# A change to a kernel

A Trainium2 kernel in raw Bass. Each change is traced through the code before it is run; then its result is given, and at the end why.

## The inputs

From the reference program:

~~~python
kernel_name = 'mk_audio_tower_d2_tok_audfeat256_r4_098c61'
~~~

The reference program's inputs, by name, type and shape:

~~~text
x: float32 [32, 375, 64]
L0_tok_w: float32 [5, 1, 64]
L0_tok_b: float32 [64]
L0_tok_gamma: float32 [64]
L0_tok_beta: float32 [64]
L0_tok_alpha: float32 [64]
L0_attn_Wq: float32 [64, 256]
L0_attn_Wk: float32 [64, 256]
L0_attn_Wv: float32 [64, 256]
L0_attn_Wo: float32 [256, 64]
L0_attn_bo: float32 [64]
L0_ffn_hl_w: float32 [4, 16, 64]
L0_ffn_hl_b: float32 [4, 16]
L0_ffn_wq: float32 [4, 4, 16, 16]
L0_ffn_wk: float32 [4, 16, 16]
L0_ffn_wv: float32 [4, 16, 16]
L0_ffn_gate_w: float32 [4, 4, 64]
L0_ffn_gate_b: float32 [4, 4]
L0_ffn_ln_g: float32 [16]
L0_ffn_ln_b: float32 [16]
L0_ffn_fc1_w: float32 [16, 16]
L0_ffn_fc1_b: float32 [16]
L0_ffn_fc2_w: float32 [16, 16]
L0_ffn_fc2_b: float32 [16]
L0_ffn_fnorm_g: float32 [16]
L0_ffn_fnorm_b: float32 [16]
L0_ffn_fgate_w: float32 [4, 64]
L1_attn_Wqkv: float32 [192, 64]
L1_attn_bqkv: float32 [192]
L1_attn_Wproj: float32 [64, 64]
L1_attn_bproj: float32 [64]
L1_attn_temperature: float32 [1, 8, 1, 1]
L1_ffn_gamma: float32 [64]
L1_ffn_beta: float32 [64]
L1_ffn_Wr: float32 [64, 8]
L1_ffn_br: float32 [8]
L1_ffn_W1: float32 [8, 64, 128]
L1_ffn_b1: float32 [8, 128]
L1_ffn_W2: float32 [8, 128, 64]
L1_ffn_b2: float32 [8, 64]
~~~

## The kernel

This version passes the check below. Parts that the changes do not touch are left out, as marked.

~~~python
from contextlib import ExitStack
import numpy as np
import concourse.bass as bass
from concourse import mybir
F32 = mybir.dt.float32
BF16 = mybir.dt.bfloat16
U32 = mybir.dt.uint32
ALU = mybir.AluOpType
ACT = mybir.ActivationFunctionType
AX = mybir.AxisListType
B, T_IN, C = 32, 375, 64
TAPS, STRIDE = 5, 2
N = (T_IN + STRIDE - 1) // STRIDE
PAD = ((N - 1) * STRIDE + TAPS - T_IN) // 2
P = N // 2
HALVES = 2
TILES = B * HALVES
TOK_EPS = 1e-3
LN_EPS = 1e-5
LN2_EPS = 1e-8
HEADS, HEAD = 8, 32
NH, NE, D = 4, 4, 16
TH, TD = 8, 8
E, HID = 8, 128
QUAD = 4
MASKED = -1.0e30
TS = float(TD) ** 0.25
TS2, TS4 = TS * TS, TS ** 4
# ... lines 29 to 45 left out
def build(nc, x_pad, weights, out, stages=5, only=False, h_in=None):
    with ExitStack() as ctx:
        def sb(name, shape, dt=F32):
            return ctx.enter_context(nc.sbuf_tensor(name, shape, dt))
        stream = sb("stream", [P, TILES, C])
# ... lines 51 to 56 left out
        def w(name, rows=128):
            a, n = WEIGHTS[name]
            return wsb[0:rows, a:a + n]
# ... lines 60 to 82 left out
def tokenizer(env, x_pad, weights, wsb):
    nc, stream, w = env["nc"], env["stream"], env["w"]
    ident, identb, ones, neg_half = env["ident"], env["identb"], env["ones"], env["neg_half"]
    CH = 4
# ... lines 87 to 90 left out
    with ExitStack() as ctx:
        def sb(name, shape, dt=F32):
            return ctx.enter_context(nc.sbuf_tensor(name, shape, dt))
# ... lines 94 to 103 left out
        rstd = sb("tok_rstd", [P, CH])
# ... lines 105 to 150 left out
        def _(dve):
# ... lines 152 to 163 left out
            for c in range(CHUNKS):
                y = stream[:, c * CT:(c + 1) * CT, :]
                dve.wait_ge(window_in[c % 2], 32 * (c // 2 + 1))
                for k in range(TAPS):
                    taps = w("conv", P)[:, k * C:(k + 1) * C].unsqueeze(1).broadcast_to([P, CT, C])
                    ins = nc.vector.tensor_tensor(prod[k][:], window[c % 2][:, :, k * C:(k + 1) * C], taps,
# ... lines 170 to 220 left out
def need(eng, sem, value):
    if not (isinstance(value, int) and value <= 0):
        eng.wait_ge(sem, value)
# ... lines 224 to 234 left out
def alibi_attention(env):
    nc, stream, w = env["nc"], env["stream"], env["w"]
    ident, identb, ones, neg_half = env["ident"], env["identb"], env["ones"], env["neg_half"]
    U = HEADS // QUAD
    SLOPES = [0.5 ** (h + 1) for h in range(HEADS)]
    with ExitStack() as ctx:
        def sb(name, shape, dt=F32):
            return ctx.enter_context(nc.sbuf_tensor("al_" + name, shape, dt))
        def psum(name, shape, dt=F32):
            return ctx.enter_context(nc.psum_tensor("al_" + name, shape, dt))
        def sem(name):
            return ctx.enter_context(nc.semaphore("al_" + name))
# ... lines 247 to 250 left out
        stats = sb("stats", [P, HALVES, 6])
        moments = sb("moments", [P, HALVES, 2])
        variance = sb("variance", [P, HALVES])
        rstd = sb("rstd", [P, HALVES])
        eps = sb("eps", [P, HALVES])
        xn = sb("xn", [P, HALVES, C])
        xT = sb("xT", [C, N])
        qT = [sb(f"qT{i}", [128, U, N]) for i in range(2)]
# ... lines 259 to 264 left out
        rec = sb("rec", [128, N])
        onT = sb("onT", [128, U, N])
        added = sb("added", [P, HALVES, C])
        S = psum("S", [128, 3, 512])
        PT = psum("PT", [128, 3, 512])
        O = psum("O", [128, 512])
        X = psum("X", [128, 512])
        rel_set, bias_set, masks_set = sem("rel_set"), sem("bias_set"), sem("masks_set")
        stats_ready, rstd_ready, xn_ready = sem("stats_ready"), sem("rstd_ready"), sem("xn_ready")
        var_set, stats_settled = sem("var_set"), sem("stats_settled")
# ... lines 275 to 289 left out
        def _(pe):
# ... lines 291 to 324 left out
            def transpose_probs(b, par, g):
# ... lines 326 to 330 left out
                for k in range(3):
                    for j in (range(2 * k, 2 * k + 2) if k < 2 else range(QUAD)):
                        lo = p[:, 1 + j // 2, (j % 2) * N:(j % 2) * N + P]
# ... lines 334 to 341 left out
            def weigh_values(b, par, g):
# ... lines 343 to 347 left out
                for c in range(2):
                    for s in range(HALVES):
                        for j in range(QUAD):
                            h = QUAD * g + j
                            val = (v[par][:, s, h * HEAD:(h + 1) * HEAD], ones[:, 0:HEAD])[c]
                            if s == 0:
                                dst = O[32 * j:32 * j + 32, c * N:(c + 1) * N]
                                src = pT[:, j // 2, (j % 2) * N:(j % 2) * N + N]
                            else:
                                dst = O[32 * j:32 * j + 32, c * N + P:(c + 1) * N]
# ... lines 358 to 488 left out
        def _(dve):
# ... lines 490 to 506 left out
            def maxima(b, g):
                u = b * U + g
                m = negmax[g % 2]
                for k in range(3):
                    dve.wait_ge(s_full, 3 * u + k + 1)
                    if k == 0:
                        src, dst = S[0:P, 0, 0:2 * N].rearrange("p (j s) -> p j s", j=QUAD), m[:, 0:QUAD]
                    else:
                        src = S[0:P, k, 0:2 * N].rearrange("p (j s) -> p j s", j=2)
                        dst = m[:, QUAD + 2 * k - 2:QUAD + 2 * k]
# ... lines 517 to 555 left out
def expert_attention(env):
    nc, stream, w = env["nc"], env["stream"], env["w"]
# ... lines 558 to 563 left out
    with ExitStack() as ctx:
        def sb(name, shape, dt=F32):
            return ctx.enter_context(nc.sbuf_tensor("ex_" + name, shape, dt))
        def two(name, shape, dt=F32):
            return [sb(f"{name}{i}", shape, dt) for i in range(2)]
        def psum(name, shape):
            return ctx.enter_context(nc.psum_tensor("ex_" + name, shape, F32))
# ... lines 571 to 577 left out
        stats = sb("stats", [P, HALVES, 6])
        moments = sb("moments", [P, HALVES, 2])
        variance = sb("variance", [P, HALVES])
        rstd = sb("rstd", [P, HALVES])
        xn = sb("xn", [P, HALVES, C])
# ... lines 583 to 587 left out
        qT = two("qT", [128, NE, N])
        qTb = two("qTb", [128, NE, N], BF16)
        vals = two("vals", [128, 2, NH, 32])
# ... lines 591 to 594 left out
        rec = sb("rec", [P, HALVES, NE, NH])
# ... lines 596 to 614 left out
        R = psum("R", [128, 3, 512])
        T = psum("T", [128, 3, 512])
        O = psum("O", [128, 512])
        X = psum("X", [128, 512])
# ... lines 619 to 624 left out
        CONSTS = 17
        DEPTH = 6
        block = ctx.enter_context(nc.Block())
        def valid(r):
            return not isinstance(r, int) or 0 <= r < B
        def row_halves(r):
            return stream[:, bass.ds(r * HALVES, HALVES), :]
# ... lines 632 to 659 left out
        def _(pool):
            count = [0]
            def const(ins):
                count[0] += 1
                ins.then_inc(sem["consts"], 1)
                pool.wait_ge(sem["consts"], count[0])
# ... lines 666 to 683 left out
            def rstds(r):
                pool.wait_ge(sem["stats_ready"], r + 1)
                nc.gpsimd.tensor_tensor(variance[:], moments[:, :, 1], eps[:], ALU.add).then_inc(sem["var_set"], 1)
                pool.wait_ge(sem["var_set"], r + 1)
                nc.gpsimd.tensor_tensor(rstd[:], variance[:], neg_half[:, 0:HALVES], ALU.pow)\
                    .then_inc(sem["rstd_ready"], 1)
            def body(t, par):
                u = (par + 0) % 2
                for e in range(NE):
# ... lines 693 to 700 left out
                    if valid(r):
                        p = pT[e % 2]
                        pool.wait_ge(sem["t_used"], 3 * (r * NE + e) + 3)
                        pool.sem_inc(sem["settled"], 1)
# ... lines 705 to 739 left out
        def _(pe):
# ... lines 741 to 790 left out
            def weigh(r, par, e):
# ... lines 792 to 796 left out
                for s in range(2):
                    for j in range(NH):
                        if s == 0:
                            dst, src = O[32 * j:32 * j + 32, 0:N], pT[e % 2][:, j // 2, (j % 2) * N:(j % 2 + 1) * N]
                        else:
                            dst, src = O[32 * j:32 * j + 32, K0:N], pT[e % 2][0:K1, 2, j * K1:(j + 1) * K1]
# ... lines 803 to 805 left out
            def body(t, par):
                rf, ru, rt, rm, rn = t - FRONT, t - UNIT, t - TAIL, t - MLP, t - FIN
                odd = 1 - par
                for e in range(NE):
# ... lines 810 to 812 left out
                    if valid(rf):
                        if e == 0:
                            pe.wait_ge(sem["xn_ready"], rf + 1)
# ... lines 816 to 852 left out
            pe.wait_ge(sem["consts"], CONSTS)
            skewed_loop(pe, body, DEPTH)
        @block.scalar
        def _(act):
            def used(name, dst, rows, cols, func=ACT.Copy, **kw):
                nc.scalar.activation(dst, X[rows, cols], func, **kw).then_inc(sem[name], 1)
# ... lines 859 to 911 left out
            act.wait_ge(sem["consts"], CONSTS)
            skewed_loop(act, body, DEPTH)
        @block.vector
        def _(dve):
# ... lines 916 to 925 left out
            def scale_shift(dst, z, r, gamma, beta, ready):
                link(tt(heads(z), heads(z), r[:].unsqueeze(2).broadcast_to([P, HALVES * NH, D]), ALU.mult))
                link(tt(z[:], z[:], over_halves(gamma), ALU.mult))
                tt(dst[:], z[:], over_halves(beta), ALU.add).then_inc(sem[ready], 1)
            def body(t, par):
                rf, ru, rt, rm, rn, rl = t - FRONT, t - UNIT, t - TAIL, t - MLP, t - FIN, t - LAST
                odd = 1 - par
                for e in range(NE):
                    nr, ne, npar = (ru, e + 1, par) if e < 3 else (rf, 0, odd)
                    if valid(nr):
                        u = nr * NE + ne
                        for k in range(3):
                            dve.wait_ge(sem["r_full"], 3 * u + k + 1)
                            if k == 0:
                                src, dst = R[0:P, 0, 0:4 * P].rearrange("p (j s) -> p j s", j=NH), negmax[ne % 2][:, 0, D::32]
                            else:
                                src = R[0:P, k, 0:2 * N].rearrange("p (j s) -> p j s", j=2)
                                dst = negmax[ne % 2][:, 1, 64 * (k - 1) + D:64 * k:32]
                            red(dst, src, AX.X, ALU.max, negate=True).then_inc(sem["r_used"], 1)
# ... lines 945 to 974 left out
                    if e == 3 and valid(rt):
# ... lines 976 to 979 left out
                        tt(gate[:].rearrange("p h n e -> p (h n) e"), flat,
                           top[:].unsqueeze(2).broadcast_to([P, HALVES * NH, NE]), ALU.mult).then_inc(sem["gs_ready"], 1)
# ... lines 982 to 984 left out
                    if e == 0 and valid(t):
                        for h in range(HALVES):
                            last = nc.vector.bn_stats(stats[:, h, :], stream[:, t * HALVES + h, :])
                        last.then_inc(sem["stats_set"], 1)
                        dve.wait_ge(sem["stats_set"], t + 1)
                        dve.sem_inc(sem["aggregate"], 1)
# ... lines 991 to 993 left out
                    if valid(nr):
                        dve.wait_ge(sem["m_full"], u + 1)
                        tt(qm[ne % 2][:], X[:, 0:N], qT[npar][:, ne, :], ALU.add).then_inc(sem["m_used"], 1)
                    if e == 2 and valid(t):
# ... lines 998 to 1002 left out
                        last.then_inc(sem["xn_ready"], 1)
# ... lines 1004 to 1008 left out
                    if e in (1, 2) and valid(rt):
# ... lines 1010 to 1015 left out
                        tt(outs[:, h], pick[:, :, 0:C].rearrange("p e (n d) -> p e n d", n=NH),
                           rec[:, h].unsqueeze(3).broadcast_to([P, NE, NH, D]), ALU.mult).then_inc(sem[name + "_used"], 1)
# ... lines 1018 to 1032 left out
            dve.wait_ge(sem["consts"], CONSTS)
            skewed_loop(dve, body, DEPTH, steps, 2 * STEPS)
def residual_rows(env, residual):
    nc, stream, w, ident, neg_half = env["nc"], env["stream"], env["w"], env["ident"], env["neg_half"]
    with ExitStack() as ctx:
        def sb(name, shape, dt=F32):
            return ctx.enter_context(nc.sbuf_tensor("re_" + name, shape, dt))
        ROWS = NH * HALVES
        stats = sb("stats", [P, ROWS, 6])
        moments = sb("moments", [P, ROWS, 2])
        eps = sb("eps", [P, ROWS])
        rstd = sb("rstd", [P, ROWS])
        xn = sb("xn", [P, ROWS, C])
        xT = sb("xT", [C, ROWS, P])
        XT = ctx.enter_context(nc.psum_tensor("re_XT", [128, 2, 512], F32))
        SX = ctx.enter_context(nc.psum_tensor("re_SX", [128, 512], F32))
        stats_set, moments_ready, var_set, rstd_ready, xn_ready, xT_full, xT_ready, sx_full, stored = [
            ctx.enter_context(nc.semaphore("re_" + n)) for n in
            "stats_set moments_ready var_set rstd_ready xn_ready xT_full xT_ready sx_full stored".split()]
        ctx.callback(clear_semaphores, nc, [stats_set, moments_ready, var_set, rstd_ready, xn_ready, xT_full, xT_ready,
# ... lines 1053 to 1055 left out
        def _(dve):
            for i in range(ROWS):
                nc.vector.bn_stats(stats[:, i, :], stream[:, i, :]).then_inc(stats_set, 1)
            dve.wait_ge(stats_set, ROWS)
            for i in range(ROWS):
                nc.vector.bn_aggr(moments[:, i, :], stats[:, i, :]).then_inc(moments_ready, 1)
            dve.wait_ge(rstd_ready, 1)
            for i in range(ROWS):
                nc.vector.tensor_scalar(xn[:, i, :], stream[:, i, :], moments[:, i, 0:1], rstd[:, i:i + 1], ALU.subtract,
                                        ALU.mult).then_inc(xn_ready, 1)
            dve.wait_ge(sx_full, 1)
            nc.vector.tensor_tensor(residual[:].rearrange("p h (n d) -> p n h d", n=NH),
                                    SX[0:P, 0:ROWS * D].rearrange("p (n h d) -> p n h d", n=NH, h=HALVES),
                                    w("hl_b", P).rearrange("p (n d) -> p n d", n=NH).unsqueeze(2)
                                    .broadcast_to([P, NH, HALVES, D]), ALU.add).then_inc(stored, 1)
        @block.gpsimd
        def _(pool):
            nc.gpsimd.memset(eps[:], LN_EPS).then_inc(var_set, 1)
            pool.wait_ge(moments_ready, ROWS)
            pool.wait_ge(var_set, 1)
            nc.gpsimd.tensor_tensor(eps[:], moments[:, :, 1], eps[:], ALU.add).then_inc(var_set, 1)
            pool.wait_ge(var_set, 2)
            nc.gpsimd.tensor_tensor(rstd[:], eps[:], neg_half[:, 0:ROWS], ALU.pow).then_inc(rstd_ready, 1)
        @block.tensor
        def _(pe):
            for i in range(ROWS):
                pe.wait_ge(xn_ready, i + 1)
                last = nc.tensor.matmul(XT[0:C, i // 4, (i % 4) * P:(i % 4 + 1) * P], xn[:, i, :], ident[0:P, 0:P],
                                        start=True, stop=True)
            last.then_inc(xT_full, 1)
            pe.wait_ge(xT_ready, 1)
            for i in range(ROWS):
                last = nc.tensor.matmul(SX[0:P, i * D:(i + 1) * D], xT[:, i, :],
                                        w("hl", C)[:, (i // HALVES) * D:(i // HALVES + 1) * D], start=True, stop=True)
            last.then_inc(sx_full, 1)
        @block.scalar
        def _(act):
            act.wait_ge(xT_full, 1)
# ... lines 1094 to 1100 stand in the diff
    with eng.Fori(0, turns) as i:
        if steps:
            steps.loop(i, per_turn)
        body(i * 2 + lo, 0)
        body(i * 2 + (lo + 1), 1)
    if steps:
        steps.end(turns)
    for t in range(B, B + depth):
        body(t, t % 2)
def taylor_attention(env):
    nc, stream, w = env["nc"], env["stream"], env["w"]
    ident, ones = env["ident"], env["ones"]
    F = TD * TD
    CH = TH * F // 128
    V1 = TD + 1
    with ExitStack() as ctx:
        def sb(name, shape, dt=F32):
            return ctx.enter_context(nc.sbuf_tensor("ta_" + name, shape, dt))
        def two(name, shape, dt=F32):
            return [sb(f"{name}{i}", shape, dt) for i in range(2)]
        def psum(name, dt=F32):
            return ctx.enter_context(nc.psum_tensor("ta_" + name, [128, 512], dt))
        def sem(name):
            return ctx.enter_context(nc.semaphore("ta_" + name))
        stats = sb("stats", [P, HALVES, 6])
        moments = two("moments", [P, HALVES, 2])
        std = two("std", [P, HALVES])
        rstd = sb("rstd", [P, HALVES])
        xn = two("xn", [P, HALVES, C])
        xT = two("xT", [C, N])
        qkv = two("qkv", [P, HALVES, 192])
        squares = two("squares", [P, HALVES, 128])
        v1 = two("v1_", [P, HALVES, TH, V1])
        norm2 = two("norm2", [P, HALVES * 16])
        norm = two("norm", [P, HALVES * 16])
# ... lines 1136 to 1151 stand in the diff
        added = sb("added", [P, HALVES, C])
        XT, QKV, KV, QQ0, QQ1, QT, Y, OUT = [psum(n) for n in ("XT", "QKV", "KV", "QQ0", "QQ1", "QT", "Y", "OUT")]
        (consts, stats_set, var_set, moments_ready, std_ready, rstd_set, xn_ready, xT_full, xT_ready, qkv_full,
         qkv_ready, squares_ready, v1_ready, norm2_ready, norm_ready, factor_set, qkn_ready, qq_ready, kk_ready,
         qqT_full, qqT_ready, kv_full, kv_ready, y_full, rec_set, y_ready, yT_full, yT_ready, out_full,
         added_set, stored) = [sem(n) for n in (
             "consts stats_set var_set moments_ready std_ready rstd_set xn_ready xT_full xT_ready qkv_full "
# ... lines 1159 to 1165 stand in the diff
            return not isinstance(r, int) or 0 <= r < B
        def row_halves(r):
            return stream[:, bass.ds(r * HALVES, HALVES), :]
        @block.gpsimd
        def _(pool):
# ... lines 1171 to 1177 stand in the diff
                                             pattern=[[-F, 2], [0, V1]], channel_multiplier=1))
            const(5, nc.gpsimd.affine_select(out=mask2[:], in_=mask2[:], compare_op=ALU.is_ge, fill=0.0, base=F - 1,
                                             pattern=[[F, 2], [0, V1]], channel_multiplier=-1))
            const(6, nc.gpsimd.affine_select(out=mask1[:], in_=mask1[:], compare_op=ALU.is_ge, fill=0.0, base=0,
                                             pattern=[[-TD, TH], [0, V1]], channel_multiplier=1))
            const(7, nc.gpsimd.affine_select(out=mask1[:], in_=mask1[:], compare_op=ALU.is_ge, fill=0.0, base=TD - 1,
                                             pattern=[[TD, TH], [0, V1]], channel_multiplier=-1))
            for n, t in enumerate(v1):
                const(8 + n, nc.gpsimd.memset(t[:], 1.0 / N))
            const(10, nc.gpsimd.memset(factor_of[:], TS))
            for h in range(HALVES):
# ... lines 1189 to 1194 stand in the diff
                    pool.wait_ge(qkn_ready, r + 1)
                    need(pool, kv_full, r - 1)
                    for h in range(HALVES):
                        k = qkn[par][:, h, C:2 * C].rearrange("p (h i) -> p h i", i=TD)
                        nc.gpsimd.tensor_tensor(kk[par][:, h], k.unsqueeze(3).broadcast_to([P, TH, TD, TD]),
                                                k.unsqueeze(2).broadcast_to([P, TH, TD, TD]), ALU.mult)\
                            .then_inc(kk_ready, 1)
            skewed_loop(pool, body, DEPTH)
        @block.tensor
        def _(pe):
            def body(t, par):
                r = t - 7
                p = (par + 7) % 2
                if valid(r):
                    pe.wait_ge(y_ready, r + 1)
                    need(pe, added_set, r)
                    for h in range(HALVES):
                        last = nc.tensor.matmul(OUT[0:C, h * P:(h + 1) * P], y[p][:, h].rearrange("p a b -> p (a b)"),
# ... lines 1213 to 1216 left out
                if valid(r):
                    pe.wait_ge(qq_ready, HALVES * (r + 1))
                    need(pe, qqT_ready, 3 * r)
                    for c in range(CH):
# ... lines 1221 to 1226 left out
                    for h in range(HALVES):
                        last = nc.tensor.transpose(QT[0:C, h * P:(h + 1) * P], qkn[p][:, h, 0:C], ident[0:P, 0:P])
                    last.then_inc(qqT_full, 1)
                    pe.wait_ge(kk_ready, HALVES * (r + 1))
                    pe.wait_ge(v1_ready, r + 1)
                    need(pe, kv_ready, 2 * r)
                    for c in range(CH + 1):
                        for h in range(HALVES):
                            if c < CH:
                                dst = KV[:, c * 2 * V1:(c + 1) * 2 * V1]
                                keys = kk[p][:, h].rearrange("p h i j -> p (h i j)")[:, c * 128:(c + 1) * 128]
                            vsrc = v1_of(p)[:, h]
                            if c < CH:
# ... lines 1240 to 1246 stand in the diff
                r = t - 6
                p = (par + 6) % 2
                if valid(r):
# ... lines 1250 to 1263 stand in the diff
                                                    skip_group_check=True)
                    last.then_inc(y_full, 1)
                r = t - 7
                p = (par + 7) % 2
                if valid(r):
                    pe.wait_ge(yT_ready, r + 1)
                    for h in range(HALVES):
                        last = nc.tensor.matmul(OUT[0:P, 256 + h * C:256 + (h + 1) * C], yT[p][:, h * P:(h + 1) * P],
                                                w("wproj", C)[:, 0:C], start=True, stop=True)
                    last.then_inc(out_full, 1)
                r = t - 2
                p = par
                if valid(r):
                    pe.wait_ge(xT_ready, r + 1)
                    need(pe, qkv_ready, r)
# ... lines 1279 to 1284 left out
                if valid(r):
                    pe.wait_ge(xn_ready, r + 1)
                    need(pe, xT_ready, r)
                    for h in range(HALVES):
                        last = nc.tensor.matmul(XT[0:C, h * P:(h + 1) * P], xn[p][:, h, :], ident[0:P, 0:P],
                                                start=True, stop=True)
                    last.then_inc(xT_full, 1)
            def v1_of(p):
                return v1[p]
            pe.wait_ge(consts, CONSTS)
            skewed_loop(pe, body, DEPTH)
        @block.scalar
        def _(act):
            def body(t, par):
                r, p = t - 7, (par + 7) % 2
# ... lines 1300 to 1305 stand in the diff
                    for i, bank in enumerate((QQ0, QQ1)):
                        act.wait_ge(qqT_full, 3 * r + i + 1)
# ... lines 1308 to 1368 stand in the diff
                    nc.vector.tensor_tensor(factor[:], norm[p][:], least[:].rearrange("p a b -> p (a b)"), ALU.max)\
                        .then_inc(factor_set, 1)
                    dve.wait_ge(factor_set, 3 * r + 1)
                    nc.vector.reciprocal(factor[:], factor[:]).then_inc(factor_set, 1)
                    dve.wait_ge(factor_set, 3 * r + 2)
# ... lines 1374 to 1380 stand in the diff
                    dve.wait_ge(qkn_ready, r + 1)
                    for h in range(HALVES):
                        q = qkn[p][:, h, 0:C].rearrange("p (h i) -> p h i", i=TD)
# ... lines 1384 to 1394 stand in the diff
                    need(dve, v1_ready, r - 1)
# ... lines 1396 to 1422 stand in the diff
    nc, stream, w = env["nc"], env["stream"], env["w"]
    ident, neg_half = env["ident"], env["neg_half"]
    with ExitStack() as ctx:
        def sb(name, shape, dt=F32):
            return ctx.enter_context(nc.sbuf_tensor("mo_" + name, shape, dt))
        def two(name, shape, dt=F32):
            return [sb(f"{name}{i}", shape, dt) for i in range(2)]
        def psum(name):
            return ctx.enter_context(nc.psum_tensor("mo_" + name, [128, 512], F32))
        stats = sb("stats", [P, HALVES, 6])
        moments = [sb(f"moments{i}", [P, HALVES, 2]) for i in range(2)]
        var = two("var", [P, HALVES])
        rstd = two("rstd", [P, HALVES])
        xn = sb("xn", [P, HALVES, C])
# ... lines 1437 to 1454 left out
        names = ("consts stats_set stats_settled moments_ready var_ready rstd_ready xn_set xg_ready xT_full xT_ready "
                 "h_full h_ready logits_full logits_set best_set behind_ready tanh_ready whichf_ready share_set "
                 "pick_set gate_ready y_full y_used weighted_set mixed_set gateT_full gateT_ready b2_full b2_used stored").split()
        (consts, stats_set, stats_settled, moments_ready, var_ready, rstd_ready, xn_set, xg_ready, xT_full, xT_ready,
         h_full, h_ready, logits_full, logits_set, best_set, behind_ready, tanh_ready, whichf_ready, share_set,
         pick_set, gate_ready, y_full, y_used, weighted_set, mixed_set, gateT_full, gateT_ready, b2_full,
         b2_used, stored) = [ctx.enter_context(nc.semaphore("mo_" + n)) for n in names]
        DEPTH = 8
        block = ctx.enter_context(nc.Block())
        def valid(r):
            return not isinstance(r, int) or 0 <= r < B
        def row_halves(r):
            return stream[:, bass.ds(r * HALVES, HALVES), :]
# ... lines 1468 to 1482 left out
        def _(pe):
            def body(t, par):
                r, p = t - 6, par
                if valid(r):
                    for h in range(HALVES):
# ... lines 1488 to 1492 left out
                        last.then_inc(y_full, 1)
# ... lines 1494 to 1534 left out
        def _(act):
            def body(t, par):
# ... lines 1537 to 1550 left out
                if valid(r):
                    act.wait_ge(gateT_full, r + 1)
                    need(act, b2_full, r - 1)
                    nc.scalar.activation(gateT[p][:], GT[0:E, 0:N], ACT.Copy).then_inc(gateT_ready, 1)
                r, p = t - 3, 1 - par
                if valid(r):
                    act.wait_ge(xT_full, r + 1)
                    need(act, h_full, E // 2 * (r - 1))
                    nc.scalar.activation(xT[p][:], XT[0:C, 0:N], ACT.Copy).then_inc(xT_ready, 1)
            skewed_loop(act, body, DEPTH)
        @block.vector
        def _(dve):
            def body(t, par):
# ... lines 1564 to 1579 left out
                if valid(r):
# ... lines 1581 to 1584 left out
                    dve.sem_inc(stats_settled, 1)
# ... lines 1586 to 1598 left out
                if valid(r):
                    dve.wait_ge(gate_ready, r + 1)
                    for h in range(HALVES):
                        dve.wait_ge(y_full, HALVES * r + h + 1)
# ... lines 1603 to 1612 left out
                if valid(r):
# ... lines 1614 to 1618 left out
                    nc.vector.tensor_tensor(row_halves(r), row_halves(r), mixed[:], ALU.add).then_inc(stored, 1)
                r, p = t - 2, par
                if valid(r):
# ... lines 1622 to 1627 left out
                    nc.vector.tensor_tensor(xn[:], xn[:], over_halves("gamma"), ALU.mult).then_inc(xn_set, 1)
                    dve.wait_ge(xn_set, 2 * r + 2)
                    need(dve, xT_full, r - 1)
                    nc.vector.tensor_tensor(xg[p][:], xn[:], over_halves("beta"), ALU.add).then_inc(xg_ready, 1)
                r, p = t, par
                if valid(r):
                    for h in range(HALVES):
                        last = nc.vector.bn_stats(stats[:, h, :], stream[:, r * HALVES + h, :])
                    last.then_inc(stats_set, 1)
                    dve.wait_ge(stats_set, r + 1)
                    dve.sem_inc(stats_settled, 1)
                    for h in range(HALVES):
                        last = nc.vector.bn_aggr(moments[p][:, h, :], stats[:, h, :])
                    last.then_inc(moments_ready, 1)
                    dve.wait_ge(moments_ready, r + 1)
# ... lines 1643 to 1647 left out
def reload(env, h_in):
    nc, stream = env["nc"], env["stream"]
    with ExitStack() as ctx:
# ... lines 1651 to 1653 left out
        def _(sp):
            o = h_in.rearrange("b (h p) c -> h p b c", h=HALVES)
            for h in range(HALVES):
                sp.dma_start(stream[:, h:TILES:HALVES, :], o[h]).then_inc(written, 16)
            sp.wait_ge(written, 32)
def write_out(env, out):
    nc, stream = env["nc"], env["stream"]
    with ExitStack() as ctx:
# ... lines 1662 to 1664 left out
        def _(sp):
            o = out.rearrange("b (h p) c -> h p b c", h=HALVES)
            for h in range(HALVES):
                sp.dma_start(o[h], stream[:, h:TILES:HALVES, :]).then_inc(written, 16)
# ... lines 1669 to 1681 left out
    for dst, src in (("wq", "Wq"), ("wk", "Wk"), ("wv", "Wv")):
# ... lines 1683 to 1705 left out
    for dst, src in (("ln_g", "ln_g"), ("ln_b", "ln_b"), ("fc2_b", "fc2_b"), ("fn_g", "fnorm_g"),
                     ("fn_b", "fnorm_b")):
# ... lines 1708 to 1737 left out
~~~

## The check

Each version is built for the chip and then run in the instruction-level simulator with its race detector on. The run must end, and the outputs must be finite and agree with the reference within bounds. A version can fail by a data race, a semaphore race, a deadlock, NaN or inf, wrong values, a read of memory that it has not written, or a refusal by the build. The simulator fills memory that was never written with NaN and refuses most reads of bytes that still belong to an earlier tile. The race detector takes semaphore waits and drains, with what follows from them, as order. Queue order serves between TensorE's matmuls and transposes, except in the row-tile case below; on another engine it does not order a compute instruction's write after an earlier compute instruction's read, whatever the distance. It also counts as data races, when nothing orders them, two engines on one PSUM bank and 32-partition quadrant, reads included; two matmuls from different row tiles of one tiling mode into one bank and quadrant; and two Pool instructions in which different Q7 cores both read or both write the same 16 partitions, the cores being counted from each operand's start partition. A wait on an engine's compute instruction covers its earlier compute instructions. Most reads of SBUF or PSUM bytes last written under another tensor's name are refused, padding included.

## Change 1, to the kernel above

~~~diff
--- before.py
+++ after.py
@@ -1094,7 +1094,7 @@
             nc.scalar.activation(xT[:].rearrange("p (k i) n -> p k (i n)", k=2), XT[0:C, :, 0:4 * P], ACT.Copy)\
                 .then_inc(xT_ready, 1)
 def skewed_loop(eng, body, depth, steps=None, per_turn=0):
-    lo = depth + depth % 2
+    lo = depth + 2 - depth % 2
     for t in range(lo):
         body(t, t % 2)
     turns = (B - lo) // 2
@@ -1136,16 +1136,15 @@
         factor = sb("factor", [P, HALVES * 16])
         factor_of = sb("factor_of", [P, HALVES, 16])
         least = sb("least", [P, HALVES, 16])
-        qkn = two("qkn", [P, HALVES, 128])
+        qkn = two("qkn", [P, HALVES, 2 * C + 1])
         qq = two("qq", [P, HALVES, TH, TD, TD])
         kk = two("kk", [P, HALVES, TH, TD, TD])
         qqT = two("qqT", [128, CH, N])
-        qT = two("qT", [C, N])
+        qT = two("qT", [C + 1, N])
         kv2 = two("kv2", [128, CH, 2 * V1])
-        kv1 = two("kv1", [C, TH, V1])
+        kv1 = two("kv1", [C + 1, TH, V1])
         mask2 = sb("mask2", [128, 2, V1])
-        mask1 = sb("mask1", [C, TH, V1])
-        ts4 = sb("ts4", [P, P])
+        mask1 = sb("mask1", [C + 1, TH, V1])
         rec = sb("rec", [P, HALVES, TH])
         y = two("y", [P, HALVES, TH, TD])
         yT = two("yT", [C, N])
@@ -1159,7 +1158,7 @@
              "qkv_ready squares_ready v1_ready norm2_ready norm_ready factor_set qkn_ready qq_ready kk_ready "
              "qqT_full qqT_ready kv_full kv_ready y_full rec_set y_ready yT_full yT_ready out_full "
              "added_set stored").split()]
-        CONSTS = 14
+        CONSTS = 18
         DEPTH = 8
         block = ctx.enter_context(nc.Block())
         def valid(r):
@@ -1171,7 +1170,7 @@
             def const(n, ins):
                 ins.then_inc(consts, 1)
                 pool.wait_ge(consts, n)
-            const(1, nc.gpsimd.memset(ts4[:], TS4))
+            const(1, nc.gpsimd.memset(qkn[0][:], 1.0))
             const(2, nc.gpsimd.memset(mask2[:], 0.5))
             const(3, nc.gpsimd.memset(mask1[:], TS2))
             const(4, nc.gpsimd.affine_select(out=mask2[:], in_=mask2[:], compare_op=ALU.is_ge, fill=0.0, base=0,
@@ -1189,6 +1188,10 @@
                 const(11 + h, nc.gpsimd.tensor_scalar(factor_of[:, h, 0:TH], w("temp", P), TS, None, ALU.mult))
             const(13, nc.gpsimd.memset(least[:], 1e-12))
             const(14, nc.gpsimd.memset(least[:, :, 0:TH], 1e-12 / TS))
+            const(15, nc.gpsimd.memset(qkn[1][:], 1.0))
+            const(16, nc.gpsimd.memset(qT[0][:], 1.0))
+            const(17, nc.gpsimd.memset(qT[1][:], 1.0))
+            const(18, nc.gpsimd.memset(mask1[C:C + 1], TS4))
             def body(t, par):
                 r = t - 4
                 if valid(r):
@@ -1240,7 +1243,7 @@
                                 last = nc.tensor.matmul(dst, keys, vsrc[:, 2 * c:2 * c + 2, :].rearrange("p a b -> p (a b)"),
                                                         start=(h == 0), stop=(h == 1))
                             else:
-                                last = nc.tensor.matmul(KV[0:C, 128:128 + TH * V1], qkn[p][:, h, C:2 * C],
+                                last = nc.tensor.matmul(KV[0:C + 1, 128:128 + TH * V1], qkn[p][:, h, C:2 * C + 1],
                                                         vsrc.rearrange("p a b -> p (a b)"),
                                                         start=(h == 0), stop=(h == 1))
                     last.then_inc(kv_full, 1)
@@ -1250,14 +1253,10 @@
                     pe.wait_ge(qqT_ready, 3 * (r + 1))
                     pe.wait_ge(kv_ready, 2 * (r + 1))
                     need(pe, y_ready, r)
-                    vals = v1_of(p)
                     for h in range(HALVES):
                         dst = Y[0:P, h * TH * V1:(h + 1) * TH * V1]
-                        for s in range(HALVES):
-                            nc.tensor.matmul(dst, ts4[:], vals[:, s].rearrange("p a b -> p (a b)"),
-                                             start=(s == 0), stop=False, skip_group_check=True)
                         nc.tensor.matmul(dst, qT[p][:, h * P:(h + 1) * P], kv1[p][:].rearrange("p a b -> p (a b)"),
-                                         start=False, stop=False, skip_group_check=True)
+                                         start=True, stop=False, skip_group_check=True)
                         for c in range(CH):
                             last = nc.tensor.matmul(dst[:, c * 2 * V1:(c + 1) * 2 * V1], qqT[p][:, c, h * P:(h + 1) * P],
                                                     kv2[p][:, c, :], start=False, stop=(c == CH - 1),
@@ -1300,6 +1299,14 @@
                 if valid(r):
                     act.wait_ge(yT_full, r + 1)
                     nc.scalar.activation(yT[p][:], OUT[0:C, 0:N], ACT.Copy).then_inc(yT_ready, 1)
+                r, p = t, par
+                if valid(r):
+                    act.wait_ge(moments_ready, r + 1)
+                    nc.scalar.activation(std[p][:], moments[p][:, :, 1], ACT.Sqrt).then_inc(std_ready, 1)
+                r, p = t - 3, (par + 3) % 2
+                if valid(r):
+                    act.wait_ge(norm2_ready, r + 1)
+                    nc.scalar.activation(norm[p][:], norm2[p][:], ACT.Sqrt).then_inc(norm_ready, 1)
                 r, p = t - 5, (par + 5) % 2
                 if valid(r):
                     need(act, y_full, r - 1)
@@ -1308,61 +1315,52 @@
                         nc.scalar.activation(qqT[p][:, 2 * i:2 * i + 2, :].rearrange("p a b -> p (a b)"), bank[:, 0:2 * N],
                                              ACT.Copy).then_inc(qqT_ready, 1)
                     act.wait_ge(qqT_full, 3 * r + 3)
-                    nc.scalar.activation(qT[p][:], QT[0:C, 0:N], ACT.Copy).then_inc(qqT_ready, 1)
-                r, p = t - 3, (par + 3) % 2
-                if valid(r):
-                    act.wait_ge(norm2_ready, r + 1)
-                    nc.scalar.activation(norm[p][:], norm2[p][:], ACT.Sqrt).then_inc(norm_ready, 1)
+                    nc.scalar.activation(qT[p][0:C], QT[0:C, 0:N], ACT.Copy).then_inc(qqT_ready, 1)
+                r, p = t - 2, par
+                if valid(r):
+                    act.wait_ge(qkv_ready, r + 1)
+                    nc.scalar.activation(squares[p][:], qkv[p][:, :, 0:128], ACT.Square).then_inc(squares_ready, 1)
                 r, p = t - 4, par
                 if valid(r):
                     need(act, y_full, r - 1)
                     nc.scalar.activation(v1[p][:, :, :, 0:TD],
                                          qkv[p][:, :, 2 * C:3 * C].rearrange("p a (b c) -> p a b c", c=TD), ACT.Copy,
                                          scale=1.0 / N).then_inc(v1_ready, 1)
-                r, p = t - 2, par
-                if valid(r):
-                    act.wait_ge(qkv_ready, r + 1)
-                    nc.scalar.activation(squares[p][:], qkv[p][:, :, 0:128], ACT.Square).then_inc(squares_ready, 1)
                 r, p = t - 1, (par + 1) % 2
                 if valid(r):
                     act.wait_ge(xT_full, r + 1)
                     nc.scalar.activation(xT[p][:], XT[0:C, 0:N], ACT.Copy).then_inc(xT_ready, 1)
-                r, p = t, par
-                if valid(r):
-                    act.wait_ge(moments_ready, r + 1)
-                    nc.scalar.activation(std[p][:], moments[p][:, :, 1], ACT.Sqrt).then_inc(std_ready, 1)
             act.wait_ge(consts, CONSTS)
             skewed_loop(act, body, DEPTH)
         @block.vector
         def _(dve):
             def body(t, par):
-                r, p = t - 7, (par + 7) % 2
-                if valid(r):
-                    dve.wait_ge(out_full, r + 1)
-                    need(dve, stored, r)
-                    nc.vector.tensor_tensor(added[:], OUT[0:P, 256:256 + HALVES * C].rearrange("p (h c) -> p h c", h=HALVES),
-                                            w("bproj", P).unsqueeze(1).broadcast_to([P, HALVES, C]), ALU.add)\
-                        .then_inc(added_set, 1)
-                r, p = t - 6, (par + 6) % 2
-                if valid(r):
-                    dve.wait_ge(y_full, r + 1)
-                    Yv = Y[0:P, 0:HALVES * TH * V1].rearrange("p (a b c) -> p a b c", a=HALVES, b=TH)
-                    nc.vector.reciprocal(rec[:], Yv[:, :, :, TD]).then_inc(rec_set, 1)
-                    dve.wait_ge(rec_set, r + 1)
-                    nc.vector.tensor_tensor(y[p][:], Yv[:, :, :, 0:TD], rec[:].unsqueeze(3).broadcast_to([P, HALVES, TH, TD]),
-                                            ALU.mult).then_inc(y_ready, 1)
-                r = t - 7
-                if valid(r):
-                    dve.wait_ge(added_set, r + 1)
-                    nc.vector.tensor_tensor(row_halves(r), row_halves(r), added[:], ALU.add).then_inc(stored, 1)
-                r, p = t - 5, (par + 5) % 2
-                if valid(r):
-                    dve.wait_ge(kv_full, r + 1)
-                    nc.vector.tensor_tensor(kv2[p][:], KV[:, 0:CH * 2 * V1].rearrange("p (a b) -> p a b", a=CH),
-                                            mask2[:].rearrange("p a b -> p (a b)").unsqueeze(1).broadcast_to([128, CH, 2 * V1]),
-                                            ALU.mult).then_inc(kv_ready, 1)
-                    nc.vector.tensor_tensor(kv1[p][:], KV[0:C, 128:128 + TH * V1].rearrange("p (a b) -> p a b", a=TH),
-                                            mask1[:], ALU.mult).then_inc(kv_ready, 1)
+                r, p = t - 1, (par + 1) % 2
+                if valid(r):
+                    dve.wait_ge(std_ready, r + 1)
+                    nc.vector.reciprocal(rstd[:], std[p][:]).then_inc(rstd_set, 1)
+                    dve.wait_ge(rstd_set, r + 1)
+                    for h in range(HALVES):
+                        last = nc.vector.tensor_scalar(xn[p][:, h, :], stream[:, r * HALVES + h, :], moments[p][:, h, 0:1],
+                                                       rstd[:, h:h + 1], ALU.subtract, ALU.mult)
+                    last.then_inc(xn_ready, 1)
+                r, p = t, par
+                if valid(r):
+                    for h in range(HALVES):
+                        nc.vector.bn_stats(stats[:, h, :], stream[:, r * HALVES + h, :]).then_inc(stats_set, 1)
+                    dve.wait_ge(stats_set, HALVES * (r + 1))
+                    dve.sem_inc(var_set, 1)
+                    for h in range(HALVES):
+                        last = nc.vector.bn_aggr(moments[p][:, h, :], stats[:, h, :])
+                    last.then_inc(var_set, 1)
+                    dve.wait_ge(var_set, 2 * (r + 1))
+                    nc.vector.tensor_scalar(moments[p][:, :, 1], moments[p][:, :, 1], LN_EPS, None, ALU.add)\
+                        .then_inc(moments_ready, 1)
+                r, p = t - 3, (par + 3) % 2
+                if valid(r):
+                    dve.wait_ge(squares_ready, r + 1)
+                    nc.vector.tensor_reduce(norm2[p][:], squares[p][:].rearrange("p h (a d) -> p (h a) d", d=TD), AX.X,
+                                            ALU.add).then_inc(norm2_ready, 1)
                 r, p = t - 4, par
                 if valid(r):
                     dve.wait_ge(norm_ready, r + 1)
@@ -1374,7 +1372,7 @@
                     nc.vector.tensor_tensor(factor[:], factor[:], factor_of[:].rearrange("p a b -> p (a b)"), ALU.mult)\
                         .then_inc(factor_set, 1)
                     dve.wait_ge(factor_set, 3 * r + 3)
-                    nc.vector.tensor_tensor(qkn[p][:].rearrange("p h (a d) -> p h a d", d=TD),
+                    nc.vector.tensor_tensor(qkn[p][:, :, 0:2 * C].rearrange("p h (a d) -> p h a d", d=TD),
                                             qkv[p][:, :, 0:128].rearrange("p h (a d) -> p h a d", d=TD),
                                             factor[:].rearrange("p (h a) -> p h a", h=HALVES).unsqueeze(3)
                                             .broadcast_to([P, HALVES, 16, TD]), ALU.mult).then_inc(qkn_ready, 1)
@@ -1384,11 +1382,22 @@
                         nc.vector.tensor_tensor(qq[p][:, h], q.unsqueeze(3).broadcast_to([P, TH, TD, TD]),
                                                 q.unsqueeze(2).broadcast_to([P, TH, TD, TD]), ALU.mult)\
                             .then_inc(qq_ready, 1)
-                r, p = t - 3, (par + 3) % 2
-                if valid(r):
-                    dve.wait_ge(squares_ready, r + 1)
-                    nc.vector.tensor_reduce(norm2[p][:], squares[p][:].rearrange("p h (a d) -> p (h a) d", d=TD), AX.X,
-                                            ALU.add).then_inc(norm2_ready, 1)
+                r, p = t - 5, (par + 5) % 2
+                if valid(r):
+                    dve.wait_ge(kv_full, r + 1)
+                    nc.vector.tensor_tensor(kv2[p][:], KV[:, 0:CH * 2 * V1].rearrange("p (a b) -> p a b", a=CH),
+                                            mask2[:].rearrange("p a b -> p (a b)").unsqueeze(1).broadcast_to([128, CH, 2 * V1]),
+                                            ALU.mult).then_inc(kv_ready, 1)
+                    nc.vector.tensor_tensor(kv1[p][:], KV[0:C + 1, 128:128 + TH * V1].rearrange("p (a b) -> p a b", a=TH),
+                                            mask1[:], ALU.mult).then_inc(kv_ready, 1)
+                r, p = t - 6, (par + 6) % 2
+                if valid(r):
+                    dve.wait_ge(y_full, r + 1)
+                    Yv = Y[0:P, 0:HALVES * TH * V1].rearrange("p (a b c) -> p a b c", a=HALVES, b=TH)
+                    nc.vector.reciprocal(rec[:], Yv[:, :, :, TD]).then_inc(rec_set, 1)
+                    dve.wait_ge(rec_set, r + 1)
+                    nc.vector.tensor_tensor(y[p][:], Yv[:, :, :, 0:TD], rec[:].unsqueeze(3).broadcast_to([P, HALVES, TH, TD]),
+                                            ALU.mult).then_inc(y_ready, 1)
                 r, p = t - 2, par
                 if valid(r):
                     dve.wait_ge(qkv_full, r + 1)
@@ -1396,27 +1405,17 @@
                     nc.vector.tensor_tensor(qkv[p][:], QKV[0:P, 0:HALVES * 192].rearrange("p (h c) -> p h c", h=HALVES),
                                             w("bqkv", P).unsqueeze(1).broadcast_to([P, HALVES, 192]), ALU.add)\
                         .then_inc(qkv_ready, 1)
-                r, p = t - 1, (par + 1) % 2
-                if valid(r):
-                    dve.wait_ge(std_ready, r + 1)
-                    nc.vector.reciprocal(rstd[:], std[p][:]).then_inc(rstd_set, 1)
-                    dve.wait_ge(rstd_set, r + 1)
-                    for h in range(HALVES):
-                        last = nc.vector.tensor_scalar(xn[p][:, h, :], stream[:, r * HALVES + h, :], moments[p][:, h, 0:1],
-                                                       rstd[:, h:h + 1], ALU.subtract, ALU.mult)
-                    last.then_inc(xn_ready, 1)
-                r, p = t, par
-                if valid(r):
-                    for h in range(HALVES):
-                        nc.vector.bn_stats(stats[:, h, :], stream[:, r * HALVES + h, :]).then_inc(stats_set, 1)
-                    dve.wait_ge(stats_set, HALVES * (r + 1))
-                    dve.sem_inc(var_set, 1)
-                    for h in range(HALVES):
-                        last = nc.vector.bn_aggr(moments[p][:, h, :], stats[:, h, :])
-                    last.then_inc(var_set, 1)
-                    dve.wait_ge(var_set, 2 * (r + 1))
-                    nc.vector.tensor_scalar(moments[p][:, :, 1], moments[p][:, :, 1], LN_EPS, None, ALU.add)\
-                        .then_inc(moments_ready, 1)
+                r, p = t - 7, (par + 7) % 2
+                if valid(r):
+                    dve.wait_ge(out_full, r + 1)
+                    need(dve, stored, r)
+                    nc.vector.tensor_tensor(added[:], OUT[0:P, 256:256 + HALVES * C].rearrange("p (h c) -> p h c", h=HALVES),
+                                            w("bproj", P).unsqueeze(1).broadcast_to([P, HALVES, C]), ALU.add)\
+                        .then_inc(added_set, 1)
+                r = t - 7
+                if valid(r):
+                    dve.wait_ge(added_set, r + 1)
+                    nc.vector.tensor_tensor(row_halves(r), row_halves(r), added[:], ALU.add).then_inc(stored, 1)
             dve.wait_ge(consts, CONSTS)
             skewed_loop(dve, body, DEPTH)
 def mixture(env):
~~~

### Trace

1. The hunks, in order.
 - `skewed_loop`: `lo = depth + 2 - depth % 2`; loop start and turn count.
 - SBUF: `qkn` 129 columns, `qT`, `kv1`, `mask1` 65 partitions, `ts4` dropped.
 - `CONSTS` 14 to 18.
 - Pool: const 1 now fills `qkn[0]`; consts 15 to 18 fill `qkn[1]`, `qT[0]`, `qT[1]`, `mask1[C:C + 1]`.
 - TensorE: the KV matmul gives 65 output rows in bank KV.
 - TensorE: the Y group loses the `ts4` matmuls; the `qT` matmul gets `start=True`.
 - ScalarE: `std` and `norm` move up, `squares` goes ahead of `v1`, and `qT` is written on `[0:C]`.

2. Loop. For depth 8, `lo` goes from 8 to 10; `turns` is (32-10)//2 = 11, so the loop covers t = 10 to 31 and the tail 32 to 39. For depth 6, `lo` goes from 6 to 8, with 12 turns covering 8 to 31. Both starts are even, so the parities 0 and 1 given to `body` stand. The smallest register row in the Taylor block is 10-7 = 3, which is valid, as are larger rows up to 31. How `steps` uses its `per_turn` in the expert block stands in lines left out.

3. Constants. Numbers 1 to 18 each raise `consts` once and Pool waits for each, so 18 agrees with `CONSTS`. `memset(mask1[C:C + 1], TS4)` is const 18, after the `affine_select` calls 6 and 7 on the same tile, with waits between. It starts at partition 64, one row. TensorE, ScalarE and VectorE all print `wait_ge(consts, CONSTS)` before their loops. The ones in column 128 of `qkn` and in row 64 of `qT` are therefore written, under those names, before any reader; VectorE and ScalarE later write only `0:2 * C` and `0:C`. No unwritten byte here.

4. The algebra. KV row 64 becomes the sum over tokens of `v1`, times `TS4` from `mask1` row 64, then times the ones row of `qT`: the same term that the `ts4` matmuls added. `start=True` on the first matmul into `dst` clears the bits over the bank on its quadrants. The h = 1 group opens after h = 0 has ended, in disjoint columns, and h = 0 gets no further addition. The Trainium skill's PSUM page says that this clears bits and not data, so the h = 0 sums remain. The `qT` matmul covers all 72 columns, so the later ones add. The KV output to 65 partitions is one bank, 72 columns from 128, ending at 200 of 512. Values hold.

5. Does the new order let every wait be met? The engines' order in trip t is now as follows.
 - ScalarE: t-7 (`yT`), t (`std`), t-3 (`norm`), t-5 (`qqT`, `qT`), t-2 (`squares`), t-4 (`v1`), t-1 (`xT`).
 - VectorE: t-1, t, t-3, t-4, t-5, t-6, t-2 (`qkv`), t-7.
 - TensorE: t-7, t-5 rows, t-6, t-7, t-2, t-1.
 VectorE t-1 waits on `std_ready` from ScalarE's trip t-1; t-3 on `squares_ready` from trip t-1; t-4 on `norm_ready` from trip t-1. These close.

6. TensorE in trip t: `y_ready` for row t-7 comes from VectorE's trip t-1; `kk_ready` and `v1_ready` for row t-5 from trip t-1; `qqT_ready` and `kv_ready` for row t-6 from trip t-1; `yT_ready` from ScalarE's first stage of trip t, which needs only TensorE's first stage. `xT_ready` for row t-2 comes from trip t-1, and `xn_ready` for row t-1 from VectorE's first stage of trip t. TensorE has no cycle of its own.

7. VectorE's t-2 block has, after `dve.wait_ge(qkv_full, r + 1)`, the unchanged line `need(dve, v1_ready, r - 1)`; it stands between the two last VectorE hunks, inside that block. It protects `qkv[p]`, which row r-2 used. With r = t-2 the value is t-3, so `v1` of row t-4 must be done. Which trip of ScalarE makes that row? The block `r, p = t - 4, par`, so the same trip t.

8. What stands ahead of that `v1` on ScalarE in trip t? Now the moved block: `act.wait_ge(qkv_ready, r + 1)` with r = t-2, which is t-1. `qkv_ready` rises once a row, by the VectorE instruction right after the `need` of step 7. Before the change, `v1` stood ahead of `squares`, so the order was open; now it is not.

9. By hand.
 - t = 2, r = 0: `need(dve, v1_ready, -1)` is skipped. VectorE sets `qkv_ready` to 1 and ScalarE squares row 0.
 - t = 3, r = 1: value 0, skipped. `qkv_ready` becomes 2.
 - t = 4, r = 2: VectorE waits for `v1_ready` >= 1. ScalarE in t = 4 first waits for `qkv_ready` >= 3, and only behind it issues `v1` of row 0, the first rise of `v1_ready`. `qkv_ready` stays at 2 and `v1_ready` at 0. Each engine's stream is in order, so neither goes on.

10. Could something else raise either semaphore? The printed `.then_inc(v1_ready, 1)` is only in ScalarE's t-4 block, and `.then_inc(qkv_ready, 1)` only in VectorE's t-2 block. All trips up to t = 9 are unrolled, so this happens ahead of the loop. TensorE then stops too, waiting in t = 5 for `kk_ready` and `v1_ready` of row 0.

11. Does a race come before t = 4? `moments[p]` at t = 2 is rewritten after VectorE's earlier reads of row 0 in t = 1, which the `stats_set` and `var_set` waits of t = 1 cover. `std[0]` at t = 2 follows `moments_ready`, a later VectorE instruction than the `reciprocal` of t = 1. `xn[0]` is rewritten at t = 3, after `qkv_full` of row 0 in t = 2, which lies behind the XT matmul of t = 1. `rstd` and `stats` are covered likewise. None found.

12. Weighing: the constants, shapes and PSUM group hold up. The cycle of `v1_ready` and `qkv_ready` in trip 4 is met on every schedule. The forecast is a hang of ScalarE and VectorE.

Verdict before the run: it deadlocks (chance of passing: 3 in 100).

### Result

The version deadlocked.

~~~text
DeadlockException: Deadlock detected!
simulate(): machine quiescent with 60 timeline(s) still parked — deadlock:
  core 0 I-6715: parked on SemWait { wait: SyncWait { sync_type: semaphore, id: 213, ant_name: Some("ta_qkn_ready"), wait_mode: sem_ge_imm, wait_value: Some(2), wait_reg: None }, receive_overhead_ns: 35 }
  core 0 I-6816: parked on SemWait { wait: SyncWait { sync_type: semaphore, id: 209, ant_name: Some("ta_v1_ready"), wait_mode: sem_ge_imm, wait_value: Some(1), wait_reg: None }, receive_overhead_ns: 29 }
[cut]
~~~

## Trying a fix

Steps 7 to 9 found it. `ta_v1_ready` 1 fits VectorE's `need` at t = 4, and also TensorE at t = 5; `ta_qkn_ready` 2 is Pool at t = 5. The message is cut. `v1` must again precede `squares`; the `need` protects `qkv[p]` and stays.

~~~diff
--- before.py
+++ after.py
@@ -1317,8 +1317,4 @@
                     act.wait_ge(qqT_full, 3 * r + 3)
                     nc.scalar.activation(qT[p][0:C], QT[0:C, 0:N], ACT.Copy).then_inc(qqT_ready, 1)
-                r, p = t - 2, par
-                if valid(r):
-                    act.wait_ge(qkv_ready, r + 1)
-                    nc.scalar.activation(squares[p][:], qkv[p][:, :, 0:128], ACT.Square).then_inc(squares_ready, 1)
                 r, p = t - 4, par
                 if valid(r):
@@ -1327,4 +1323,8 @@
                                          qkv[p][:, :, 2 * C:3 * C].rearrange("p a (b c) -> p a b c", c=TD), ACT.Copy,
                                          scale=1.0 / N).then_inc(v1_ready, 1)
+                r, p = t - 2, par
+                if valid(r):
+                    act.wait_ge(qkv_ready, r + 1)
+                    nc.scalar.activation(squares[p][:], qkv[p][:, :, 0:128], ACT.Square).then_inc(squares_ready, 1)
                 r, p = t - 1, (par + 1) % 2
                 if valid(r):
~~~

In trip t, `v1` of row t-4 now stands ahead of the `qkv_ready` wait; its own wait is for `y_full` of row t-6, which TensorE reaches from results of trip t-1. VectorE's `need` is then met, `qkv_ready` rises and `squares` follows. No count or space changes. The other reused buffers, traced through the new order, stay behind existing waits. What remains is `lo` in blocks with left-out lines, above all `steps`, and a hidden value error; both look unlikely. Chance of passing: 90 in 100.

The patched version passed the check.

The pass confirms the swap as the cure in the simulator: it restores the old order of `v1` and `squares`, adds no wait, and gives up only that part of the change. The rest was checked with it; no run tested the constants, the shapes, the new `lo` or VectorE's order alone. The patched version was not run on a chip. The printed lines show no second place to mend. The try's trace of the reused buffers rests in part on TensorE lines that are left out: the reads of `qq`, for one, stand in lines 1221 to 1226.

## Why change 1 failed

The rule is in the code: each engine's stream meets its waits in order, so two streams in which each waits ahead of the increment that the other needs cannot go on. Before the change, `v1` ahead of `squares` kept this apart. A chip would hang as well, since its engines have separate instruction streams that meet only through semaphores; not run there.

The trace in hindsight. The forecast of a deadlock was right, by the right cause. Steps 7 to 9 decided it and hold. Step 10 is false in one part: TensorE stops in trip 5 on `v1_ready` of row 0, but not on `kk_ready`. VectorE's t-4 block stands ahead of its t-2 block, so `qkn_ready` reaches 1 in trip 4 and Pool makes `kk` of row 0. The patched version keeps the new constants and the 65-row shapes, so its pass bears out steps 3 and 4 in the simulator. Step 2 left the expert block's `steps` open; with the new `lo` kept, the pass settles that for the simulator too.

To carry over. When blocks are reordered inside a software-pipelined loop, list for each wait the trip and place of its increment on the other engine, the back-pressure waits that reuse a buffer included. Run by hand the first trip in which such a wait has a positive value.
